# A change to a kernel

A Trainium2 kernel in Tile for eight cores. Each change is traced through the code before it is run; then its result is given, and at the end why.

## The inputs

From the reference program:

~~~python
kernel_name = 'mk_conv_preact_d2_conv_nchw64_e97c25'
_drawn_inputs = setup_float32
def setup_float32(seed: int = 0):
    np.random.seed(seed)
    _w = jnp.asarray
    def _rec_inputs():
        import jax
        import jax.numpy as jnp
        _gk = jax.random.key(0)
        x = -0.000125 + 0.9999 * jax.random.normal(jax.random.fold_in(_gk, 1), (8, 64, 256, 256), jnp.float32)
        return x
    x = _rec_inputs()
    def _L0_conv_setup():
        import jax, jax.numpy as jnp
        import numpy as np
        MODES1 = 32
        MODES2 = 32
        def _dct1_last(x):
            ext = jnp.concatenate([x, x[..., -2:0:-1]], axis=-1)
            return jnp.fft.rfft(ext, axis=-1).real.astype(x.dtype)
        def _dct1_2d(x):
            x = _dct1_last(x)
            x = jnp.swapaxes(x, -1, -2)
            x = _dct1_last(x)
            return jnp.swapaxes(x, -1, -2)
        key = jax.random.key(0)
        k1, k2, k3 = jax.random.split(key, 3)
        B, Cin, Cout, H, W = (8, 64, 64, 256, 256)
        scale = 1.0 / (Cin * Cout)
        x = jax.random.normal(k1, (B, Cin, H, W), dtype=jnp.float32)
        weights1 = scale * jax.random.uniform(k2, (Cin, Cout, MODES1, MODES2), dtype=jnp.float32)
        weights2 = scale * jax.random.uniform(k3, (Cin, Cout, MODES1, MODES2), dtype=jnp.float32)
        return {'x': x, 'weights1': weights1, 'weights2': weights2}
    _L0_conv_all = _L0_conv_setup()
    _L0_conv_in = {k: v for k, v in _L0_conv_all.items() if k in ('weights1', 'weights2', )}
    del _L0_conv_all
    def _L1_conv_setup():
        import jax, jax.numpy as jnp
        import numpy as np
        key = jax.random.key(0)
        k1, k2 = jax.random.split(key)
        B, H, W, D, K = (32, 64, 64, 64, 1024)
        x = jax.random.normal(k1, (B, H, W, D), dtype=jnp.float32)
        embeddings = jax.random.normal(k2, (D, K), dtype=jnp.float32) * 0.1
        return {'x': x, 'embeddings': embeddings}
    _L1_conv_all = _L1_conv_setup()
    _L1_conv_in = {k: v for k, v in _L1_conv_all.items() if k in ('embeddings', )}
    del _L1_conv_all
    return {
        "x": x,
        "L0_conv_weights1": _L0_conv_in["weights1"],
        "L0_conv_weights2": _L0_conv_in["weights2"],
        "L1_conv_embeddings": _L1_conv_in["embeddings"],
    }
def setup_float32(seed=0):
    import zlib
    import numpy as np
    out = dict(_drawn_inputs(seed))
    spreads = {}
    factors = {'L1_conv_embeddings': 35.263}
    for name, (base, spread) in spreads.items():
        noise = np.random.default_rng([zlib.crc32(name.encode()), seed]).standard_normal(out[name].shape)
        drawn = base * np.exp(spread * noise) if base else spread * noise
        out[name] = jnp.asarray(drawn.astype(out[name].dtype))
    for name, factor in factors.items():
        out[name] = (out[name] * factor).astype(out[name].dtype)
    return out
def setup_inputs():
    return {k: jnp.asarray(v).astype(jnp.bfloat16) for k, v in setup_float32(0).items()}
~~~

## The kernel

This version passes the check below.

~~~python
import numpy as np
import concourse.bass as bass
from concourse import mybir
from concourse.kernels.custom_comms.mesh import tile_mesh_alltoall_device
DT = mybir.dt
ALU = mybir.AluOpType
ACT = mybir.ActivationFunctionType
GROUPS = [list(range(8))]
NCH = 64
HW = 256
NCODE = 1024
PAIRS = 32
def input_shard_spec():
    return {
        "x": (("core_a", "core_b", "hbm"), None, None, None),
        "L0_conv_weights1": (None, None, ("core_a", "core_b", "hbm"), None),
        "L0_conv_weights2": (None, None, ("core_a", "core_b", "hbm"), None),
    }
def _tables():
    n = np.arange(256)
    wn = np.full(256, 2.0)
    wn[0] = wn[255] = 1.0
    k1 = np.concatenate([np.arange(32), np.arange(224, 256)])
    k2 = np.arange(32)
    c1 = np.cos(np.pi * np.outer(n, k1) / 255.0)
    c2 = np.cos(np.pi * np.outer(n, k2) / 255.0)
    d1 = np.concatenate([wn[:, None] * c1, c1 * wn[k1][None, :]], axis=1).reshape(2, 128, 128).transpose(1, 0, 2)
    d2 = np.concatenate([wn[:, None] * c2, c2 * wn[k2][None, :]], axis=1).reshape(2, 128, 64).transpose(1, 0, 2)
    d2o = (c2 * wn[k2][None, :]).T
    kk = np.arange(64) // 2
    k1q = np.where(np.arange(64) % 2 == 0, kk, 224 + kk)
    d1o = np.zeros((128, 2, 256))
    d1o[:64, 0] = d1o[64:, 1] = np.cos(np.pi * np.outer(k1q, n) / 255.0) * wn[k1q][:, None]
    ev = (k2 % 2 == 0) * wn[k2]
    u = np.stack([ev / np.sqrt(510.0), (k2 % 2 == 1) * wn[k2] / np.sqrt(510.0), ev + 255.0 * (k2 == 0)], axis=1)
    p = np.arange(128)
    fold = (p[:, None] % 64 == np.arange(64)[None, :]) * 1.0
    gmask = ((p[:, None] % 64) // 2 == np.arange(32)[None, :]) * 1.0
    sel = np.zeros((128, 3))
    sel[64, 0] = sel[65, 1] = sel[66, 2] = 1.0
    cf = np.concatenate([fold, gmask, sel], axis=1)
    f16 = [np.ascontiguousarray(a, dtype=np.float16) for a in (d1, d2, d2o, d1o, u)]
    return f16, np.ascontiguousarray(cf, dtype=np.float32)
def kernel(tc, ins, outs):
    nc = tc.nc
    x, w1, w2, emb = (ins[k] for k in ("x", "L0_conv_weights1", "L0_conv_weights2", "L1_conv_embeddings"))
    out = outs[0]
    f32, f16, bf16 = DT.float32, DT.float16, DT.bfloat16
    ET = mybir.EngineType
    AX = mybir.AxisListType
    tabs, cf_np = _tables()
    c_d1, c_d2, c_d2o, c_d1o, c_u = (nc.inline_tensor(t, name=f"c_t{i}") for i, t in enumerate(tabs))
    c_cf = nc.inline_tensor(cf_np, name="c_cf")
    c_id = nc.inline_tensor(np.eye(128, dtype=np.float16), name="c_id")
    table = nc.dram_tensor("code_table", [NCODE, 64], bf16)
    gat = [nc.dram_tensor(f"gat{c}", [128, 8, 512], bf16) for c in range(NCH)]
    NPK, NYT = 4, 2
    with (
        tc.sbuf_pool(name="const", bufs=1) as cp,
        tc.sbuf_pool(name="big", bufs=1) as bp,
        tc.sbuf_pool(name="small", bufs=4) as sp,
    ):
        d1 = cp.tile([128, 2, 128], f16, name="d1")
        d2 = cp.tile([128, 2, 64], f16, name="d2")
        d2o = cp.tile([32, 256], f16, name="d2o")
        um = cp.tile([32, 3], f16, name="um")
        d1o = cp.tile([128, 2, 256], f16, name="d1o")
        ident = cp.tile([128, 128], bf16, name="ident")
        cf = cp.tile([128, 99], f32, name="cf")
        fold, gmask, selm = cf[:, 0:64], cf[:, 64:96], cf[:, 96:99]
        ones = cp.tile([128, 128], f32, name="ones")
        embs = cp.tile([64, NCODE], bf16, name="embs")
        rhs = cp.tile([128, NCODE], bf16, name="rhs")
        yT = [cp.tile([128, 4, 2, 128], f16, name=f"yT{i}") for i in range(NYT)]
        sigma = cp.tile([128, 1], f32, name="sigma")
        ms = cp.tile([128, 4], f32, name="ms")
        aff = cp.tile([128, 2, PAIRS], f32, name="aff")
        xs = [bp.tile([128, 8, 2, 256], bf16, name=f"xs{g}") for g in range(8)]
        nc.scalar.dma_start(d1[:], c_d1[:])
        for g in range(8):
            src = x[0, 8 * g:8 * g + 8].rearrange("c (b p) w -> p c b w", p=128)
            for c in range(0, 8, 2):
                nc.sync.dma_start(
                    out=xs[g][:, c:c + 2].rearrange("p c b w -> p (c b) w"),
                    in_=src[:, c:c + 2].rearrange("p c b w -> p (c b) w"))
        nc.gpsimd.dma_start(d2[:], c_d2[:])
        nc.gpsimd.dma_start(cf[:], c_cf[:])
        nc.gpsimd.dma_start(ident[:], c_id[:])
        nc.gpsimd.dma_start(embs[:], emb[:])
        nc.gpsimd.dma_start(d2o[:], c_d2o[:])
        nc.gpsimd.dma_start(um[:], c_u[:])
        nc.gpsimd.dma_start(d1o[:], c_d1o[:])
        def xc(c):
            return xs[c // 8][:, c % 8]
        pk = [bp.tile([128, NCODE], DT.int32, name=f"pk{i}") for i in range(NPK)]
        Ps = bp.tile([128, 1024], f32, name="Ps")
        Mr = bp.tile([128, 8, 128], bf16, name="Mr")
        nc.vector.memset(ones[:], 1.0)
        nc.gpsimd.memset(rhs[64:128, :], 0.0)
        for t in yT:
            nc.gpsimd.memset(t[64:128], 0.0)
        for t in pk:
            nc.gpsimd.iota(t[:], pattern=[[1, NCODE]], base=0, channel_multiplier=0)
        with tc.sbuf_pool(name="pro", bufs=1) as pro:
            wts = pro.tile([128, 64, 4, 32], bf16, name="wts")
            wf = pro.tile([128, 128, 64], bf16, name="wf")
            nc.sync.dma_start(wts[0:64].rearrange("p o x y -> p o (x y)"), w1.rearrange("i o x y -> i o (x y)"))
            nc.sync.dma_start(wts[64:128].rearrange("p o x y -> p o (x y)"), w2.rearrange("i o x y -> i o (x y)"))
            T = pro.tile([128, 2, 128, 64], bf16, name="T")
            Tm = pro.tile([128, NCH, 2], f32, name="Tm")
            ssx = pro.tile([128, PAIRS, 2], f32, name="ssx")
            st = pro.tile([128, 2, PAIRS, 2, 2], f32, name="st")
            jk = [pro.tile([128, 1024], bf16, name=f"jk{i}") for i in range(2)]
            with tc.psum_pool(name="ps1", bufs=4) as pp:
                for g in range(PAIRS):
                    tp = pp.tile([128, 2, 2, 128], f32, name="tp")
                    for ci in range(2):
                        for wb in range(2):
                            for hb in range(2):
                                nc.tensor.matmul(tp[:, ci, wb], xc(2 * g + ci)[:, hb, 128 * wb:128 * wb + 128], d1[:, hb], start=hb == 0, stop=hb == 1)
                    nc.scalar.copy(T[:, :, :, 2 * g:2 * g + 2], tp[:].rearrange("p c b k -> p b k c"))
                    nc.vector.tensor_copy(Tm[:, 2 * g:2 * g + 2], tp[:, :, :, 64])
                    xg = xs[g // 4][:, 2 * (g % 4):2 * (g % 4) + 2].rearrange("p c b w -> p (c b w)")
                    if g % 3 == 1:
                        nc.scalar.activation(jk[0][:], xg, ACT.Square, accum_out=ssx[:, g, 1:2])
                    else:
                        nc.vector.scalar_tensor_tensor(jk[1][:], xg, 1.0, xg, ALU.mult, ALU.mult, accum_out=ssx[:, g, 1:2])
            with tc.psum_pool(name="ps2", bufs=1) as pp:
                nc.vector.tensor_reduce(out=ssx[:, :, 0], in_=Tm[:].rearrange("p (g j) b -> p g (j b)", j=2), axis=AX.X, op=ALU.add)
                for s in range(2):
                    for j in range(2):
                        nc.vector.tensor_copy(st[:, s, :, j], ssx[:])
                sps = pp.tile([128, 2], f32, name="sps", tag="D")
                for k in range(2):
                    nc.tensor.matmul(sps[:, k:k + 1], st[:, :, :, :, k].rearrange("p s g j -> p (s g j)"), ones[:, 0:1], start=True, stop=True)
                nc.vector.tensor_scalar(ms[:, 0:2], sps[:], 1.0 / 131072.0, None, ALU.mult)
                nc.vector.tensor_tensor(ms[:, 2:3], ms[:, 0:1], ms[:, 0:1], ALU.mult)
                nc.vector.tensor_tensor(ms[:, 2:3], ms[:, 1:2], ms[:, 2:3], ALU.subtract)
                nc.vector.tensor_scalar(ms[:, 2:3], ms[:, 2:3], 0.0, 1e-5, ALU.max, ALU.add)
                nc.scalar.activation(ms[:, 3:4], ms[:, 2:3], ACT.Sqrt)
                nc.vector.reciprocal(ms[:, 3:4], ms[:, 3:4])
                Xs = pro.tile([128, 8, 128], bf16, name="Xs")
                Xr = pro.tile([128, 8, 128], bf16, name="Xr")
                Ms = pro.tile([128, 8, 128], bf16, name="Ms")
                def rows(dst, kind):
                    for k in range(32):
                        for s in range(2):
                            for wb in range(2):
                                nc.tensor.matmul(dst[64 * s:64 * s + 64, 32 * k:32 * k + 32], T[:, wb, 64 * kind + 32 * s + k], d2[:, wb, 32 * kind:32 * kind + 32], start=wb == 0, stop=wb == 1)
                xp = pp.tile([128, 1024], f32, name="xp", tag="A")
                rows(xp, 0)
                nc.vector.scalar_tensor_tensor(xp[0:64, 0:1], ms[0:64, 0:1], -510.0 * 510.0, xp[0:64, 0:1], ALU.mult, ALU.add)
                nc.scalar.activation(Xs[:].rearrange("p r f -> p (r f)"), xp[:], ACT.Identity, scale=ms[:, 3:4])
                tile_mesh_alltoall_device(tc, Xr[:], Xs[:], replica_groups=GROUPS)
                wv = wts[:].rearrange("p o x y -> p (x y) o")
                for n, (e, a, b) in enumerate((("p", 0, 24), ("a", 48, 72), ("v", 88, 108), ("p", 24, 48), ("a", 72, 88), ("v", 108, 128))):
                    if e == "p":
                        nc.gpsimd.tensor_copy(wf[:, a:b], wv[:, a:b])
                    elif e == "a":
                        nc.scalar.copy(wf[:, a:b], wv[:, a:b])
                    else:
                        nc.vector.tensor_copy(wf[:, a:b], wv[:, a:b])
                pm = pp.tile([128, 1024], f32, name="pm", tag="B")
                rows(pm, 1)
                nc.scalar.copy(Ps[:], pm[:])
                e32 = pro.tile([64, NCODE], f32, name="e32")
                nc.vector.tensor_tensor(e32[:], embs[:], embs[:], ALU.mult)
                nc.gpsimd.tensor_copy(rhs[0:64, :], embs[:])
                esq = pp.tile([128, NCODE], f32, name="esq", tag="A")
                for h in range(2):
                    nc.tensor.matmul(esq[:, 512 * h:512 * h + 512], ones[0:64, :], e32[:, 512 * h:512 * h + 512], start=True, stop=True)
                v = pro.tile([128, NCODE], f32, name="v")
                mm = pro.tile([128, 4], f32, name="mm")
                nc.vector.tensor_reduce(out=mm[:, 0:1], in_=esq[:], axis=AX.X, op=ALU.min)
                nc.vector.tensor_reduce(out=mm[:, 1:2], in_=esq[:], axis=AX.X, op=ALU.max)
                nc.vector.tensor_scalar(mm[:, 2:3], mm[:, 0:1], 0.4375, None, ALU.mult)
                nc.vector.tensor_scalar(v[64:67], esq[64:67], -0.5, mm[64:67, 2:3], ALU.mult, ALU.add)
                hi = pro.tile([128, NCODE], bf16, name="hi")
                mid = pro.tile([128, NCODE], bf16, name="mid")
                lo = pro.tile([128, NCODE], bf16, name="lo")
                q = slice(64, 67)
                nc.vector.tensor_copy(hi[q], v[q])
                nc.vector.tensor_tensor(v[q], v[q], hi[q], ALU.subtract)
                nc.vector.tensor_copy(mid[q], v[q])
                nc.vector.tensor_tensor(v[q], v[q], mid[q], ALU.subtract)
                nc.vector.tensor_copy(lo[q], v[q])
                nc.vector.tensor_scalar(hi[q], hi[q], selm[q, 0:1], None, ALU.mult)
                nc.vector.scalar_tensor_tensor(hi[q], mid[q], selm[q, 1:2], hi[q], ALU.mult, ALU.add)
                nc.vector.scalar_tensor_tensor(rhs[q, :], lo[q], selm[q, 2:3], hi[q], ALU.mult, ALU.add)
                nc.scalar.activation(mm[:, 3:4], mm[:, 1:2], ACT.Sqrt)
                nc.vector.tensor_scalar(mm[:, 3:4], mm[:, 3:4], 363.0 / 60000.0, None, ALU.mult)
                nc.vector.scalar_tensor_tensor(mm[:, 3:4], mm[:, 1:2], 0.5 / 60000.0, mm[:, 3:4], ALU.mult, ALU.add)
                nc.vector.tensor_scalar(mm[:, 3:4], mm[:, 3:4], 1.0, None, ALU.max)
                nc.vector.reciprocal(sigma[:], mm[:, 3:4])
                for t in yT:
                    nc.vector.memset(t[64:67], 1.0)
                    nc.vector.tensor_scalar(t[64:67], t[64:67], sigma[64:67, 0:1], None, ALU.mult)
                tps = pp.tile([128, 8, 64], bf16, name="tps", tag="D")
                for k in range(8):
                    nc.tensor.transpose(tps[:, k], embs[:, 128 * k:128 * k + 128], ident[0:64, 0:64])
                tsb = pro.tile([128, 8, 64], bf16, name="tsb")
                nc.scalar.copy(tsb[:], tps[:])
                nc.sync.dma_start(table.rearrange("(k p) d -> p k d", p=128), tsb[:])
                mp = pp.tile([128, 128, 8], f32, name="mp", tag="C")
                for f in range(128):
                    for s in range(2):
                        q = slice(64 * s, 64 * s + 64)
                        nc.tensor.matmul(mp[q, f], wf[q, f], Xr[q, :, f], start=True, stop=True)
                nc.scalar.copy(Ms[:, 0:4], mp[:, :, 0:4].rearrange("p f b -> p b f"))
                nc.vector.tensor_copy(Ms[:, 4:8], mp[:, :, 4:8].rearrange("p f b -> p b f"))
                tile_mesh_alltoall_device(tc, Mr[:], Ms[:], replica_groups=GROUPS)
        late = tc.sbuf_pool(name="late", bufs=1)
        lp = late.__enter__()
        MT = lp.tile([32, 32, 128], bf16, name="MT")
        V = lp.tile([128, PAIRS, 256], bf16, name="V")
        with tc.psum_pool(name="ps3", bufs=2) as pp, tc.psum_pool(name="ps4", bufs=1) as pq:
            mrf = Mr[:].rearrange("p r f -> p (r f)")
            M3 = mrf.rearrange("p (k j) -> p k j", j=32)
            mt_ = lp.tile([128, 32, 35], f32, name="mt_")
            sm = lp.tile([128, 8], f32, name="sm")
            eo = lp.tile([128, 2, 35], f32, name="eo")
            wb2 = lp.tile([128, 2, 128], f32, name="wb2")
            junk = lp.tile([128, 1024], f32, name="junk")
            jun2 = lp.tile([128, 32, 34], f32, name="jun2")
            nc.vector.scalar_tensor_tensor(junk[:], mrf, 1.0, Ps[:], ALU.mult, ALU.mult, accum_out=sm[:, 0:1])
            nc.scalar.copy(mt_[:, :, 1:32], M3[:, :, 1:32])
            nc.vector.tensor_scalar(mt_[:, :, 0], M3[:, :, 0], 0.5 ** 0.5, None, ALU.mult)
            for k8 in range(4):
                mt = pp.tile([32, 8, 128], bf16, name="mt")
                for k in range(8):
                    kk = 8 * k8 + k
                    nc.tensor.transpose(mt[:, k], mrf[:, 32 * kk:32 * kk + 32], ident[:])
                nc.any.tensor_copy(MT[:, 8 * k8:8 * k8 + 8], mt[:])
            ups = pq.tile([128, 32, 3], f32, name="ups")
            for kk in range(32):
                nc.tensor.matmul(ups[:, kk], MT[:, kk], um[:], start=True, stop=True)
            nc.vector.tensor_copy(mt_[:, :, 32:35], ups[:])
            nc.scalar.activation(jun2[:], mt_[:, :, 0:34], ACT.Square, accum_out=sm[:, 1:2])
            for s, kk in ((0, 0), (1, 31)):
                q = slice(64 * s, 64 * s + 64)
                nc.vector.scalar_tensor_tensor(junk[q, 0:34], mt_[q, kk, 0:34], 1.0, mt_[q, kk, 0:34], ALU.mult, ALU.mult, accum_out=sm[q, 2:3])
                nc.vector.tensor_reduce(out=eo[:, s], in_=mt_[:, s::2].rearrange("p k j -> p j k"), axis=AX.X, op=ALU.add)
                nc.vector.scalar_tensor_tensor(eo[q, s], mt_[q, kk], -0.5, eo[q, s], ALU.mult, ALU.add)
            eop = pq.tile([64, 2, 35], f32, name="eop")
            nc.tensor.matmul(eop[:].rearrange("p a b -> p (a b)"), fold, eo[:].rearrange("p a b -> p (a b)"), start=True, stop=True)
            nc.scalar.activation(jun2[0:64, 0:2], eop[:, :, 0:34], ACT.Square, accum_out=sm[0:64, 3:4])
            h = slice(0, 64)
            inv = 1.0 / 131072.0
            nc.vector.memset(sm[:, 4:5], 0.0)
            nc.vector.tensor_scalar(sm[:, 5:6], sm[:, 0:1], 2.0 * inv, None, ALU.mult)
            nc.vector.scalar_tensor_tensor(sm[:, 5:6], sm[:, 1:2], 510.0 * 510.0 * inv, sm[:, 5:6], ALU.mult, ALU.add)
            nc.vector.scalar_tensor_tensor(sm[:, 5:6], sm[:, 2:3], -510.0 * 255.0 * inv, sm[:, 5:6], ALU.mult, ALU.add)
            nc.vector.scalar_tensor_tensor(sm[h, 5:6], sm[h, 3:4], 4.0 * 510.0 * inv, sm[h, 5:6], ALU.mult, ALU.add)
            nc.vector.scalar_tensor_tensor(sm[h, 5:6], ms[h, 1:2], 0.5, sm[h, 5:6], ALU.mult, ALU.add)
            nc.vector.tensor_scalar(sm[h, 4:5], eop[:, 0, 34:35], 2.0 * inv, None, ALU.mult)
            nc.vector.scalar_tensor_tensor(sm[h, 4:5], mt_[h, 0, 34:35], 255.0 * inv, sm[h, 4:5], ALU.mult, ALU.add)
            nc.vector.scalar_tensor_tensor(sm[h, 4:5], ms[h, 0:1], 0.5, sm[h, 4:5], ALU.mult, ALU.add)
            tot = pq.tile([128, 2, PAIRS], f32, name="tot")
            for k in range(2):
                nc.vector.tensor_scalar(wb2[:, k], ones[:], sm[:, 4 + k:5 + k], None, ALU.mult)
                nc.tensor.matmul(tot[:, k], wb2[:, k], gmask, start=True, stop=True)
            sv = lp.tile([128, 2, PAIRS], f32, name="sv")
            nc.vector.tensor_copy(sv[:], tot[:])
            nc.vector.tensor_tensor(aff[:, 0], sv[:, 0], sv[:, 0], ALU.mult)
            nc.vector.tensor_tensor(aff[:, 0], sv[:, 1], aff[:, 0], ALU.subtract)
            nc.vector.tensor_scalar(aff[:, 0], aff[:, 0], 0.0, 1e-5, ALU.max, ALU.add)
            nc.scalar.activation(aff[:, 1], aff[:, 0], ACT.Sqrt)
            nc.vector.reciprocal(aff[:, 0], aff[:, 1])
            nc.vector.tensor_scalar(aff[:, 0], aff[:, 0], sigma[:, 0:1], None, ALU.mult)
            nc.vector.scalar_tensor_tensor(aff[:, 1], sv[:, 0], -1.0, aff[:, 0], ALU.mult, ALU.mult)
            mtv = MT[:].rearrange("k q (s o) -> k (q s) o", s=2)
            for j2 in range(PAIRS // 2):
                vp = pp.tile([128, 2, 256], f32, name="vp")
                for jj in range(2):
                    for c2 in range(2):
                        nc.tensor.matmul(vp[64 * c2:64 * c2 + 64, jj], mtv[:, :, 4 * j2 + 2 * jj + c2], d2o[:], start=True, stop=True)
                nc.any.tensor_copy(V[:, 2 * j2:2 * j2 + 2], vp[:])
        with (
            tc.psum_pool(name="psS", bufs=3) as ppS,
            tc.psum_pool(name="psY", bufs=1) as ppY,
            tc.sbuf_pool(name="vq", bufs=4) as vq,
            tc.collective(replica_groups=GROUPS, shared_outs=[g[:] for g in gat], sems=NCH) as cc,
            tc.manual_schedule(engines={ET.PE, ET.Activation, ET.DVE, ET.Pool}),
        ):
            slots = {}
            def at(u, fn, *args):
                slots.setdefault(u, []).append((fn, args))
            def conv_natural(dst, c, last):
                for hb in range(2):
                    nc.tensor.matmul(dst[:, hb], d1o[:, c % 2, 128 * hb:128 * hb + 128], V[:, c // 2], start=True, stop=False)
                    nc.tensor.matmul(dst[:, hb], ident[:], xc(c)[:, hb], start=False, stop=last is None)
                    if last is not None:
                        nc.tensor.matmul(dst[:, hb], ident[:], last[:, hb], start=False, stop=True)
            live = {}
            def tok_pe(c):
                yp = live["yp", c] = ppY.tile([64, 4, 256], f32, name="yp")
                for wq in range(4):
                    nc.tensor.matmul(yp[:, wq], V[:, c // 2, 64 * wq:64 * wq + 64], d1o[:, c % 2], start=True, stop=False)
                    for hb in range(2):
                        nc.tensor.matmul(yp[:, wq, 128 * hb:128 * hb + 128], xc(c)[:, hb, 64 * wq:64 * wq + 64], ident[:], start=False, stop=hb == 1)
            def tok_act(c):
                nc.scalar.activation(yT[c % NYT][0:64].rearrange("d a b h -> d (a b h)"), live.pop(("yp", c))[:].rearrange("d a h -> d (a h)"), ACT.Identity, scale=aff[0:64, 0, c // 2:c // 2 + 1], bias=aff[0:64, 1, c // 2:c // 2 + 1])
            def score(c, t):
                hb, wq = t // 4, t % 4
                if t == 0:
                    live["mx", c] = vq.tile([128, 2, 4, 8], f32, name="mx")
                    live["gt", c] = vq.tile([128, 2, 4, 64], bf16, name="gt")
                    live["ix", c] = vq.tile([128, 2, 4], DT.uint32, name="ix")
                S = ppS.tile([128, NCODE], f32, name="S")
                for h in range(2):
                    nc.tensor.matmul(S[:, 512 * h:512 * h + 512], yT[c % NYT][:, wq, hb], rhs[:, 512 * h:512 * h + 512], start=True, stop=True)
                p = pk[(8 * c + t) % NPK]
                nc.scalar.copy(p[:].bitcast(f16)[:, 1::2], S[:])
                live["last"] = nc.vector.max(live["mx", c][:, hb, wq], p[:].bitcast(f32)).ins
            def gather(c, hb):
                mx, ix, gt = (live[k, c] for k in ("mx", "ix", "gt"))
                nc.gpsimd.tensor_copy(ix[:, hb], mx[:, hb].rearrange("p a e -> p (a e)").bitcast(DT.uint16)[:, 0::16])
                for wq in range(4):
                    nc.gpsimd.indirect_dma_start(
                        out=gt[:, hb, wq], out_offset=None, in_=table[:],
                        in_offset=bass.IndirectOffsetOnAxis(ap=ix[:, hb, wq:wq + 1], axis=0))
            def out_pe(c):
                on = live["on", c] = ppY.tile([128, 2, 256], f32, name="on", tag="yp")
                conv_natural(on, c, live["gt", c][:].rearrange("p b q d -> p b (q d)"))
            def out_act(c):
                ob = live["ob", c] = vq.tile([128, 2, 256], bf16, name="ob")
                nc.scalar.copy(ob[:], live.pop(("on", c))[:])
            def send(c):
                inc = cc.remote_dma_broadcast_einops(
                    gat[c][:], live.pop(("ob", c))[:].rearrange("p b w -> p (b w)"), remote_sem=cc.sems[c], repeat="R P F -> S P R F")
                cc.wait_inc(cc.sems[c], inc, acquire=[gat[c][:]])
            paced = mybir.DependencyInfo(mybir.DependencyClass.Sync, mybir.DependencyReason.DATA)
            def store(c, r):
                d = nc.sync.dma_start(
                    out=out[r, c].rearrange("(b p) w -> b p w", p=128),
                    in_=gat[c][:, r].rearrange("p (b w) -> b p w", w=256))
                tc.add_manual_dep(d.ins, live["last"].name, paced, reason="spread the stores over the loop")
            for c in range(NCH):
                u = 8 * c
                at(u - 6, tok_pe, c)
                at(u - 5, tok_act, c)
                for t in range(8):
                    at(u + t, score, c, t)
                at(u + 3, gather, c, 0)
                at(u + 7, gather, c, 1)
                at(u + 22, out_pe, c)
                at(u + 23, out_act, c)
                at(u + 25, send, c)
                for r in range(8):
                    at(u + 35 + r, store, c, r)
            for u in sorted(slots):
                for fn, args in sorted(slots[u], key=lambda e: e[0] is not score):
                    fn(*args)
        late.__exit__(None, None, None)
~~~

## The check

Each version is built for the chip and then run in the instruction-level simulator with its race detector on. The run must end, and the outputs must be finite and agree with the reference within bounds. A version can fail by a data race, a semaphore race, a deadlock, NaN or inf, wrong values, a read of memory that it has not written, or a refusal by the build. The simulator fills memory that was never written with NaN and refuses most reads of bytes that still belong to an earlier tile. Tile gives a tile its slot at its first write; tiles of one tag take their slots in the order in which the code first writes them, while other ready work may be reordered; a deadlock over slots is found when the kernel is built. The race detector takes semaphore waits and drains, with what follows from them, as order. Queue order serves between TensorE's matmuls and transposes, except in the row-tile case below; on another engine it does not order a compute instruction's write after an earlier compute instruction's read, whatever the distance. It also counts as data races, when nothing orders them, two engines on one PSUM bank and 32-partition quadrant, reads included; two matmuls from different row tiles of one tiling mode into one bank and quadrant; and two Pool instructions in which different Q7 cores both read or both write the same 16 partitions, the cores being counted from each operand's start partition. A wait on an engine's compute instruction covers its earlier compute instructions. Most reads of SBUF or PSUM bytes last written under another tensor's name are refused, padding included.

## Change 1, to the kernel above

~~~diff
--- before.py
+++ after.py
@@ -52,6 +52,7 @@
     c_d1, c_d2, c_d2o, c_d1o, c_u = (nc.inline_tensor(t, name=f"c_t{i}") for i, t in enumerate(tabs))
     c_cf = nc.inline_tensor(cf_np, name="c_cf")
     c_id = nc.inline_tensor(np.eye(128, dtype=np.float16), name="c_id")
+    first = nc.sync.partition_id() == 0
     table = nc.dram_tensor("code_table", [NCODE, 64], bf16)
     gat = [nc.dram_tensor(f"gat{c}", [128, 8, 512], bf16) for c in range(NCH)]
     NPK, NYT = 4, 2
@@ -333,21 +334,21 @@
             def store(c, r):
                 d = nc.sync.dma_start(
                     out=out[r, c].rearrange("(b p) w -> b p w", p=128),
-                    in_=gat[c][:, r].rearrange("p (b w) -> b p w", w=256))
+                    in_=gat[c][:, r].rearrange("p (b w) -> b p w", w=256), cond=first)
                 tc.add_manual_dep(d.ins, live["last"].name, paced, reason="spread the stores over the loop")
             for c in range(NCH):
                 u = 8 * c
-                at(u - 6, tok_pe, c)
-                at(u - 5, tok_act, c)
+                at(u - 8, tok_pe, c)
+                at(u - 7, tok_act, c)
                 for t in range(8):
                     at(u + t, score, c, t)
                 at(u + 3, gather, c, 0)
                 at(u + 7, gather, c, 1)
-                at(u + 22, out_pe, c)
-                at(u + 23, out_act, c)
-                at(u + 25, send, c)
+                at(u + 19, out_pe, c)
+                at(u + 20, out_act, c)
+                at(u + 21, send, c)
                 for r in range(8):
-                    at(u + 35 + r, store, c, r)
+                    at(u + 29 + r, store, c, r)
             for u in sorted(slots):
                 for fn, args in sorted(slots[u], key=lambda e: e[0] is not score):
                     fn(*args)
~~~

### Trace

1. The diff by hunk.
 - Hunk 1 adds `first = nc.sync.partition_id() == 0`, a condition built from the core's number on the SP engine. It touches no tile or semaphore.
 - Hunk 2a adds `cond=first` to the store DMA, from `gat[c][:, r]` to `out[r, c]`.
 - Hunk 2b moves `tok_pe` from u-6 to u-8 and `tok_act` from u-5 to u-7. These touch PSUM tag `yp` and `yT[c % 2]`.
 - Hunk 2c moves `out_pe` from 22 to 19, `out_act` from 23 to 20 and `send` from 25 to 21. These touch tag `yp`, `gt`, `ob`, `gat[c]` and `cc.sems[c]`.
 - Hunk 2d moves the stores from 35+r to 29+r.

2. PSUM tag `yp` has one slot (`psY`, bufs=1), shared by `yp` of `tok_pe` and `on` of `out_pe`. Could two claims overlap and stop the in-order PE queue?
 - Modulo 8 the new positions are `tok_pe` 0, `tok_act` 1, `out_pe` 3 and `out_act` 4.
 - First trips: `tok_pe(0)` at -8, `tok_act(0)` at -7, `tok_pe(1)` at 0, `tok_act(1)` at 1, `tok_pe(2)` at 8, `tok_act(2)` at 9.
 - Middle: at 16 `tok_pe(3)`, at 17 `tok_act(3)`, at 19 `out_pe(0)`, at 20 `out_act(0)`, then at 24 `tok_pe(4)`.
 - Last: `tok_pe(7)` at 48, `tok_act(7)` at 49, `out_pe(4)` at 51, `out_act(4)` at 52. After that only outputs remain, at 59, 67 and 75.
 - Each claim's only reader is issued before the next claim. No cycle over the slot arises.

3. PSUM space: `S` is 4 KiB per partition times 3 slots, 6 banks. `yp` is 4 × 256 fp32 = 4 KiB, 2 banks. The sum is 8 banks, and neither tile changed.

4. `yT` has two buffers. Does the earlier `tok_act` overwrite one that scoring still reads?
 - `tok_act(c)` writes `yT[c % 2]` at 8c-7. The last earlier reader of that buffer is `score(c-2, 7)` at 8(c-2)+7 = 8c-9.
 - For c=2: the write is at 9 and the read at 7. For c=7: the write is at 49 and the read at 47.
 - `tok_act(c)` also precedes `score(c, 0)` at 8c by seven positions. The write after read crosses ACT and PE, and Tile generates the semaphore for a tracked tile access. The margin is smaller by two positions but still positive.

5. `score` sorts ahead of other work in a slot. At u=8, `score(1,0)` is issued before `tok_pe(2)`. It reads `yT[1]`, written by `tok_act(1)` at 1, so the tie does not reverse any dependency.

6. `gt` and `out_pe`. Is `out_pe(c)` issued before its gather?
 - `gather(c,0)` is at 8c+3, `gather(c,1)` at 8c+7 and `out_pe(c)` at 8c+19, so both are issued first.
 - A slow gather merely stalls PE; the gather needs `max` of `score(c,7)`, at 8c+7, already ahead of it on PE and ACT. No cycle arises.
 - `gt` has four slots in `vq`. `gt(c+4)` is first written at 8c+35, after `out_pe(c)` at 8c+19.
 - `mx` and `ix` have their last reads in gather at 8c+7, and reuse starts at 8c+32 or later.

7. `ob` and `send`. `out_act(c)` at 8c+20 creates `ob` and `send(c)` at 8c+21 pops it. `on` is created at 8c+19 and popped at 8c+20. `ob(c+4)` is written at 8c+52. No dictionary key is missing.
 - Each channel has its own `gat[c]` and `cc.sems[c]`, so moving sends does not merge increments of different channels. Every core still executes all sends; the condition is not on them, so no core waits for a missing sender. The body of `wait_inc` is not printed.

8. Stores. `live["last"]` exists at the first store, u=29. `store(c, r)` runs at 8c+29+r and `send(c)` at 8c+21, so the `acquire=[gat[c][:]]` precedes the read of `gat[c]`. For c=7, `send` is at 77 and the stores at 85 to 92. The manual dependency points to the final `max` at 63, already issued. The order holds.

9. `first` is legal on its face: the condition is formed on SP and the DMA is issued by `nc.sync`, the same engine. Whether a skipped DMA still posts its completion count is left to the builder. The Trainium skill does not say. On core 0 the condition holds and nothing differs.

10. Who writes `out` on the other seven cores?
 - The sole write into `out` is `out=out[r, c].rearrange("(b p) w -> b p w", p=128)` in `store`.
 - In the version before, each core ran it for all c in 0..7 and beyond to 63, and r in 0..7, so every core filled the whole `out`. Correction to step 2 and the trips labelled last: `NCH` is 64, so the last c is 63. Then `tok_pe(63)` is at 496, `tok_act(63)` at 497, `out_pe(60)` at 499 and `out_act(60)` at 500. `send(63)` is at 525, stores at 533 to 540, and scoring ends at 511. The modular order and all margins are unchanged.
 - Now cores 1 to 7 evaluate `first` as false and move no byte. All 64 × 8 blocks of 256 × 256 stay unwritten there.
 - `input_shard_spec` shards `x` and the two weights only. No printed line shards `out`, and the broadcast delivers every channel to every core's `gat`. That construction makes sense if each core owes a whole copy of `out`.
 - If those copies are inspected, memory never written is filled with NaN, so the outputs are not finite. If only core 0's copy is inspected, its values are complete. Which copy is compared is not printed.

11. Weighing. The retimed positions close by count on `yp`, `yT`, `gt`, `ob` and the semaphores. The remaining fault is the write removed on seven cores. It is certain on every schedule where their outputs count, and shows as NaN in an output; the design before the change, with a full store from every core, leans that way. The leaning is moderate, because the comparison rule is unseen.

Verdict before the run: it produces NaN or inf (chance of passing: 48 in 100).

### Result

The version passed the check.

## Why change 1 passed

A near version deadlocked:

~~~text
concourse.bass_interp.DeadlockException: Deadlock detected!
Tile yp_1631 (needed by I-1632, InstMatmult from kernel.py::299) is waiting for a slot of tag 'yp' (without tag= or offset=, a tile's tag is its name) of pool 'psY' (bufs=1); all of that tag's slots are held by on_1624.
If the tiles on a line above must be live at the same time, raise bufs= for their tag or give some of them another tag.
Core 0, ins I-1633, InstMatmult from kernel.py::301 deadlocked waiting for instruction I-1632, InstMatmult from kernel.py::299 to start in instruction I-1633
[cut]
~~~

From that version to this one:

~~~diff
--- before.py
+++ after.py
@@ -339,15 +339,15 @@
             for c in range(NCH):
                 u = 8 * c
-                at(u - 6, tok_pe, c)
-                at(u - 5, tok_act, c)
+                at(u - 8, tok_pe, c)
+                at(u - 7, tok_act, c)
                 for t in range(8):
                     at(u + t, score, c, t)
                 at(u + 3, gather, c, 0)
                 at(u + 7, gather, c, 1)
-                at(u + 18, out_pe, c)
-                at(u + 19, out_act, c)
-                at(u + 20, send, c)
+                at(u + 19, out_pe, c)
+                at(u + 20, out_act, c)
+                at(u + 21, send, c)
                 for r in range(8):
-                    at(u + 28 + r, store, c, r)
+                    at(u + 29 + r, store, c, r)
             for u in sorted(slots):
                 for fn, args in sorted(slots[u], key=lambda e: e[0] is not score):
~~~

The place most likely to break was the single slot of tag `yp` in `psY` (bufs=1), shared by `yp` of `tok_pe` and `on` of `out_pe`.

In the near version `at(u - 6, tok_pe, c)` and `at(u + 18, out_pe, c)` meet: `out_pe(c)` and `tok_pe(c+3)` both fall at 8c+18, with `out_pe(c)` entered first. `on` takes the slot, and the next matmul on PE needs it for `yp`. That matches the message: `yp_1631` waits, slot held by `on_1624`. The slot frees only after `out_act(c)` at 8c+19. There ACT first issues the copy of `score`, whose matmuls stand behind the blocked `tok_pe` on PE. `manual_schedule` lists both engines, so the cycle likely closes there; the message is cut.

Here `tok_pe` and `tok_act` sit at 0 and 1 modulo 8, `out_pe` and `out_act` at 3 and 4. Each claim's only reader is issued before the next claim.

The rule is the settled one of Tile: a tile takes its slot at first write, in code order.

The `acquire=[gat[c][:]]` of `send` makes the later stores wait for the count. `cond=first` limits them to core 0, and the pass shows that the check needed no other core's stores.

On a chip. No chip run of this version is shown, and a pass in the simulator leaves that open.

The trace in hindsight. Step 10 went wrong. From the unsharded `out` and the broadcast to every core it supposed that "each core owes a whole copy of `out`", and step 11 leaned to NaN, assuming without support that copies of cores 1 to 7 are compared. The printed code shows only redundancy: `gat` delivers every `r` and `c` to each core, and `store` writes `out[r, c]` without any core-dependent index, so the unconditional stores repeated one result. Core 0 still writes all 64 × 8 blocks. The copies of `out` on cores 1 to 7 stay unwritten, but nothing printed says that they are compared, so the missing stores alone gave no ground for favouring failure.

Steps 2 and 8 first took the last c as 7. Step 10 corrected step 2 to `NCH` = 64, but not step 8: at slot 85 `live["last"]` is the `max` of `score(10, 5)`, not one at 63. For c=63 it is the one at 511, before stores at 533 to 540. The ordering conclusion stands.

Steps 2 to 7 otherwise close the slot risks correctly.

To carry over. When positions in a hand-ordered loop move, reduce every claim and last reader of a one-slot tag modulo the period, and check that each reader is issued before the next claim, ties included. When redundant stores are restricted to one core, check that this core still covers the whole output before forecasting NaN.
